# Four staging buffers for the layer-1 root-term stores, with the vector engine's degree, scale and one-hot work reordered around them

A Trainium2 kernel in raw Bass, reviewed for correctness before it was run.

## The reference

~~~python
import numpy as np
import jax
import jax.numpy as jnp
def _softmax(x, axis=-1):
    return jax.nn.softmax(x, axis=axis)
def _gelu(x):
    return jax.nn.gelu(x, approximate=True)
def _silu(x):
    return jax.nn.silu(x)
def _sigmoid(x):
    return jax.nn.sigmoid(x)
def _layernorm(x, axis=-1, eps=1e-05):
    m = jnp.mean(x, axis=axis, keepdims=True)
    v = jnp.var(x, axis=axis, keepdims=True)
    return (x - m) / jnp.sqrt(v + eps)
def _scatter_add(tgt, idx, src, axis=0):
    return tgt.at[idx].add(src)
def _segment_sum(src, seg, n):
    return jax.ops.segment_sum(src, seg, n)
kernel_name = 'mk_gnn_ffn_d1_gnn_r32_8581ef'
def setup_inputs(seed: int=0):
    np.random.seed(seed)
    _w = jnp.asarray
    def _rec_inputs():
        import jax
        import jax.numpy as jnp
        _gk = jax.random.key(seed)
        x = -0.0003713 + 1 * jax.random.normal(jax.random.fold_in(_gk, 1), (3125, 256), jnp.float32)
        src = jax.random.randint(jax.random.fold_in(_gk, 2), (50000,), 0, 3125, jnp.int32)
        dst = jax.random.randint(jax.random.fold_in(_gk, 3), (50000,), 0, 3125, jnp.int32)
        _o = jnp.argsort(dst, stable=True)
        src = src[_o]
        dst = dst[_o]
        return (x, src, dst)
    x, src, dst = _rec_inputs()
    def _L0_gnn_setup():
        import jax, jax.numpy as jnp
        import numpy as np
        N = 50000
        E = 12500
        D_IN = 256
        D_HID = 256
        D_OUT = 256
        def _sage_conv(x, edge_index, W_l, W_r, b):
            src, dst = (edge_index[0], edge_index[1])
            msgs = x[src]
            agg_sum = jax.ops.segment_sum(msgs, dst, num_segments=x.shape[0])
            deg = jax.ops.segment_sum(jnp.ones((edge_index.shape[1],), x.dtype), dst, num_segments=x.shape[0])
            agg = agg_sum / jnp.maximum(deg, 1.0)[:, None]
            return agg @ W_l + x @ W_r + b
        key = jax.random.key(seed)
        ks = jax.random.split(key, 8)
        x = jax.random.normal(ks[0], (N, D_IN), dtype=jnp.float32)
        edge_index = jax.random.randint(ks[1], (2, E), 0, N, dtype=jnp.int64)
        def glorot(k, fan_in, fan_out):
            lim = float(np.sqrt(6.0 / (fan_in + fan_out)))
            return jax.random.uniform(k, (fan_in, fan_out), jnp.float32, -lim, lim)
        return {'x': x, 'edge_index': edge_index, 'W1_l': glorot(ks[2], D_IN, D_HID), 'W1_r': glorot(ks[3], D_IN, D_HID), 'b1': jnp.zeros((D_HID,), jnp.float32), 'W2_l': glorot(ks[4], D_HID, D_OUT), 'W2_r': glorot(ks[5], D_HID, D_OUT), 'b2': jnp.zeros((D_OUT,), jnp.float32)}
    _L0_gnn_all = _L0_gnn_setup()
    _L0_gnn_in = {k: v for k, v in _L0_gnn_all.items() if k in ('W1_l', 'W1_r', 'b1', 'W2_l', 'W2_r', 'b2')}
    del _L0_gnn_all
    def _L0_ffn_setup():
        import jax, jax.numpy as jnp
        import numpy as np
        NUM_EXPERTS = 8
        TOP_K = 2
        B, S, D = (8, 256, 256)
        def _moe(tokens, router_w, w1, b1, w2, b2):
            N = tokens.shape[0]
            E = router_w.shape[0]
            logits = tokens.astype(jnp.float32) @ router_w.astype(jnp.float32).T
            probs = jax.nn.softmax(logits, axis=-1)
            rw, re = jax.lax.top_k(probs, TOP_K)
            if TOP_K > 1:
                rw = rw / jnp.maximum(rw.sum(-1, keepdims=True), 1e-12)
            rw = rw.astype(tokens.dtype)
            combine = jnp.zeros((N, E), tokens.dtype).at[jnp.arange(N)[:, None], re].set(rw)
            out = tokens
            for e in range(E):
                h = jax.nn.gelu(tokens @ w1[e] + b1[e], approximate=False)
                y = h @ w2[e] + b2[e]
                out = out + combine[:, e:e + 1] * y
            return out
        key = jax.random.key(seed)
        ks = jax.random.split(key, 4)
        scale = 1.0 / np.sqrt(D).astype(np.float32)
        return {'input_embeddings': jax.random.normal(ks[0], (B, S, D), jnp.float32), 'router_w': jax.random.normal(ks[1], (NUM_EXPERTS, D), jnp.float32) * scale, 'w1': jax.random.normal(ks[2], (NUM_EXPERTS, D, D), jnp.float32) * scale, 'b1': jnp.zeros((NUM_EXPERTS, D), jnp.float32), 'w2': jax.random.normal(ks[3], (NUM_EXPERTS, D, D), jnp.float32) * scale, 'b2': jnp.zeros((NUM_EXPERTS, D), jnp.float32)}
    _L0_ffn_all = _L0_ffn_setup()
    _L0_ffn_in = {k: v for k, v in _L0_ffn_all.items() if k in ('router_w', 'w1', 'b1', 'w2', 'b2')}
    del _L0_ffn_all
    return {'x': x, 'src': src, 'dst': dst, 'L0_gnn_W1_l': _L0_gnn_in['W1_l'], 'L0_gnn_W1_r': _L0_gnn_in['W1_r'], 'L0_gnn_b1': _L0_gnn_in['b1'], 'L0_gnn_W2_l': _L0_gnn_in['W2_l'], 'L0_gnn_W2_r': _L0_gnn_in['W2_r'], 'L0_gnn_b2': _L0_gnn_in['b2'], 'L0_ffn_router_w': _L0_ffn_in['router_w'], 'L0_ffn_w1': _L0_ffn_in['w1'], 'L0_ffn_b1': _L0_ffn_in['b1'], 'L0_ffn_w2': _L0_ffn_in['w2'], 'L0_ffn_b2': _L0_ffn_in['b2']}
def reference(x, src, dst, L0_gnn_W1_l, L0_gnn_W1_r, L0_gnn_b1, L0_gnn_W2_l, L0_gnn_W2_r, L0_gnn_b2, L0_ffn_router_w, L0_ffn_w1, L0_ffn_b1, L0_ffn_w2, L0_ffn_b2):
    import jax
    import jax.numpy as jnp
    def _L0_gnn_ref(x, edge_index, W1_l, W1_r, b1, W2_l, W2_r, b2):
        import jax, jax.numpy as jnp
        import numpy as np
        N = 50000
        E = 12500
        D_IN = 256
        D_HID = 256
        D_OUT = 256
        def _sage_conv(x, edge_index, W_l, W_r, b):
            src, dst = (edge_index[0], edge_index[1])
            msgs = x[src]
            agg_sum = jax.ops.segment_sum(msgs, dst, num_segments=x.shape[0])
            deg = jax.ops.segment_sum(jnp.ones((edge_index.shape[1],), x.dtype), dst, num_segments=x.shape[0])
            agg = agg_sum / jnp.maximum(deg, 1.0)[:, None]
            return agg @ W_l + x @ W_r + b
        h = _sage_conv(x, edge_index, W1_l, W1_r, b1)
        h = jax.nn.relu(h)
        out = _sage_conv(h, edge_index, W2_l, W2_r, b2)
        return out
    def _L0_ffn_ref(input_embeddings, router_w, w1, b1, w2, b2):
        import jax, jax.numpy as jnp
        import numpy as np
        NUM_EXPERTS = 8
        TOP_K = 2
        B, S, D = (8, 256, 256)
        def _moe(tokens, router_w, w1, b1, w2, b2):
            N = tokens.shape[0]
            E = router_w.shape[0]
            logits = tokens.astype(jnp.float32) @ router_w.astype(jnp.float32).T
            probs = jax.nn.softmax(logits, axis=-1)
            rw, re = jax.lax.top_k(probs, TOP_K)
            if TOP_K > 1:
                rw = rw / jnp.maximum(rw.sum(-1, keepdims=True), 1e-12)
            rw = rw.astype(tokens.dtype)
            combine = jnp.zeros((N, E), tokens.dtype).at[jnp.arange(N)[:, None], re].set(rw)
            out = tokens
            for e in range(E):
                h = jax.nn.gelu(tokens @ w1[e] + b1[e], approximate=False)
                y = h @ w2[e] + b2[e]
                out = out + combine[:, e:e + 1] * y
            return out
        b, s, d = input_embeddings.shape
        tokens = input_embeddings.reshape(b * s, d)
        return _moe(tokens, router_w, w1, b1, w2, b2).reshape(b, s, d)
    edge_index = jnp.stack([src, dst])
    x = x + _L0_gnn_ref(_layernorm(x, axis=-1), edge_index, L0_gnn_W1_l, L0_gnn_W1_r, L0_gnn_b1, L0_gnn_W2_l, L0_gnn_W2_r, L0_gnn_b2)
    x = x + _L0_ffn_ref(_layernorm(x, axis=-1)[None], L0_ffn_router_w, L0_ffn_w1, L0_ffn_b1, L0_ffn_w2, L0_ffn_b2)[0]
    return x
_drawn_inputs = setup_inputs
def setup_inputs(seed=0):
    import zlib
    import numpy as np
    out = dict(_drawn_inputs(seed))
    spreads = {'L0_gnn_b1': (0.0, 0.1),
     'L0_gnn_b2': (0.0, 0.1),
     'L0_ffn_b1': (0.0, 0.378),
     'L0_ffn_b2': (0.0, 0.1)}
    factors = {}
    for name, (base, spread) in spreads.items():
        noise = np.random.default_rng([zlib.crc32(name.encode()), seed]).standard_normal(out[name].shape)
        drawn = base * np.exp(spread * noise) if base else spread * noise
        out[name] = jnp.asarray(drawn.astype(out[name].dtype))
    for name, factor in factors.items():
        out[name] = (out[name] * factor).astype(out[name].dtype)
    return out
~~~

## The kernel before

This version passed the check below.

Parts that the change does not touch are left out, as marked.

~~~python
from contextlib import ExitStack
import concourse.bass as bass
from concourse import mybir
F32 = mybir.dt.float32
F16 = mybir.dt.float16
I32 = mybir.dt.int32
U32 = mybir.dt.uint32
ALU = mybir.AluOpType
ACT = mybir.ActivationFunctionType
AX = mybir.AxisListType
RMAX = bass.bass_isa.ReduceOp.max
P = 128
EPS = 1e-5
EXPONENT_AT = 23
def build(nc, x, src, dst, w1l, w1r, b1, w2l, w2r, b2, router_w, ew1, eb1, ew2, eb2, out):
    N, D = x.shape
    E = src.shape[0]
    KD = D // P
    NT = -(-N // P)
    LAST = N - (NT - 1) * P
    WD = 5
    KEYS = NT * WD
    GW = 8
    HALF = 2
    OF_BANK = 4
    NW = NT * P // WD
    NGROUP = NW // GW
    WPP = P
    NG = NW // WPP
    PARTS = ((0, 3), (3, NG))
    NEED = [-(-(t + 1) * P // (GW * WD)) for t in range(NT)]
    LEAD = 2
    FIRST_GROUPS = NEED[LEAD - 1]
    X_PARTS = ((0, 2), (2, 6), (6, 12), (12, 18), (18, NT - 1), (NT - 1, NT))
    LN_PARTS = ((0, 2), (2, 6), (6, 12), (12, 18), (18, NT))
    DEG_AT = 400
    RUN = 125
    FIRSTS = 4
    CHUNK = FIRSTS * RUN
    NCH = E // CHUNK
    ALL_COLS = 400
    ALL_ROWS = E // ALL_COLS
    AC = NT * P + GW * WD
    SPARE_AT = NT * P
    NE = router_w.shape[0]
    TOPK = 2
    BATCH = 4
    FIRST_OF = (0, 4, 8, 12, 16, 20, 23)
    NB = len(FIRST_OF)
    IN_BATCH = [b - a for a, b in zip(FIRST_OF, FIRST_OF[1:] + (NT,))]
    KEPT = 2 * BATCH
    LAST_AT = (NB - 1) * BATCH + IN_BATCH[-1] - 1
    SUMS = 4
    PAIR = 2 * P
    REGION = N + PAIR + (-(N + PAIR)) % 16
    MAX_PAIRS = (TOPK * N) // PAIR + NE
    UNITS = 4
    MIN_ROUNDS = -(-TOPK * N // (PAIR * UNITS))
    MAX_ROUNDS = -(-MAX_PAIRS // UNITS)
    NTAB = UNITS * MAX_ROUNDS + 4
    MID_BATCH = 3
    XW = D + 8
    COEF, CHOSEN, NODE_ID = D, D + TOPK, D + 2 * TOPK
# ... lines 64 to 66 left out
    with ExitStack() as ctx:
        def sb(name, shape, dt):
            return ctx.enter_context(nc.sbuf_tensor(name, shape, dt))
        def sem(name):
            return ctx.enter_context(nc.semaphore(name))
        bank = [ctx.enter_context(nc.psum_tensor(f"bank{i}", [P, 512], F32)) for i in range(4, 8)]
        counts_ps = ctx.enter_context(nc.psum_tensor("counts_ps", [P, 4, 512], F32))
        z1_dram = nc.dram_tensor("z1_dram", (NT * P, D), F32, kind="Internal").ap()
        z2_dram = nc.dram_tensor("z2_dram", (NT * P, D), F32, kind="Internal").ap()
        y2_dram = nc.dram_tensor("y2_dram", (NT * P, 2 * D), F16, kind="Internal").ap()
        xs_dram = nc.dram_tensor("xs_dram", (NE * REGION + PAIR + TOPK * P, XW), F32, kind="Internal").ap()
# ... lines 78 to 112 left out
        STEP = 4
        STEPS = ALL_COLS // STEP
# ... lines 115 to 219 left out
        FREE_TILES = 2 * KD * D // P
# ... lines 221 to 275 left out
                 "masks", "prefix", "slots", "flag_out", "all_in", "all_free", "all_keys", "all_onehot",
                 "all_counted", "y_free", "z2_last", "all_window", "all_kept", "all_done", "deg_eq", "deg_counted", "all_degrees",
                 "held", "pool_held", "pool_step", "z1_in", "table", "ends", "padded", "zeros", "meta_in",
                 "ew_in", "b1_in", "xe_tr", "xe_t_in", "hid", "ge_in", "ye_ps", "ye_in",
                 "ysum_in", "rdeg_in", "w1_in"]
        S = {n: sem(n) for n in names}
        for n in ("next_in", "wl_in", "wr_in", "w2_in", "b_in", "var1_in", "rstd1_in", "rel_in"):
            S[n] = sem(n)
        x1_in = [sem(f"x1_in{c}") for c in range(len(X_PARTS))]
        z_out = [sem(f"z_out{q}") for q in range(2)]
        DIRECT = 2
        CHUNKS = ((0, 5), (5, 10), (10, 15), (15, 20), (20, NT - DIRECT))
        NQ = len(CHUNKS)
        y2_in = [sem(f"y2_in{c}") for c in range(NQ)]
        chain = sem("dve_chain")
        chunk_in = [sem(f"chunk_in{q}") for q in range(2)]
        run_in = [sem(f"run_in{q}") for q in range(2)]
        scattered = [sem(f"scattered{q}") for q in range(2)]
        xe_in = [sem(f"xe_in{s}") for s in range(2)]
        ye_out = [sem(f"ye_out{u}") for u in range(UNITS)]
        block = ctx.enter_context(nc.Block(no_gpsimd_drain=True))
        runs_src = src[0:E].rearrange("(p c) -> p c", c=RUN)
        runs_dst = dst[0:E].rearrange("(p c) -> p c", c=RUN)
        chunks = dst.rearrange("(p c) -> p c", c=CHUNK)
        runs_of_dst = dst.rearrange("(p c) -> p c", c=RUN)
        nrm_of = (nrm[:, :], xt[:, :])
        nrm_t_of = (nrm_t[:, :], zi[:, :])
        z_of = (zt[:, :], yo[:, :].bitcast(F32))
        out_of = (bank[1], bank[3])
        turned_of = (bank[0], bank[2])
        sizes = [(hi - lo) * WPP for lo, hi in PARTS]
        key_at = (counts_ps[0:RUN, 0, 0:sizes[0]], counts_ps[0:RUN, 3, 0:sizes[1]])
        lo_at = (counts_ps[0:RUN, 1, 0:sizes[0]], counts_ps[0:RUN, 3, sizes[1]:2 * sizes[1]])
        rel_at = (counts_ps[0:RUN, 2, 0:sizes[0]], counts_ps[0:RUN, 2, 0:sizes[1]])
        def tile_rows(ap, t):
            return ap[bass.ds(t * P, P), :]
        def all_z1(engine):
            for q in range(2):
                engine.wait_ge(z_out[q], 16 * len(range(q, NT, 2)))
        def groups_of(t):
            return range(NEED[t + LEAD - 1], NEED[t + LEAD]) if t + LEAD < NT else range(0)
        def pad_experts(engine, of):
            engine.wait_ge(S["ends"], 1)
            engine.wait_ge(S["zeros"], 1)
            for e in of:
                end = engine.value_load(end_i[0:1, e:e + 1], min_val=e * REGION, max_val=e * REGION + N)
                engine.dma_start(xs_dram[bass.ds(end, PAIR), :].rearrange("(h p) n -> p h n", p=P),
                                 pad_t.rearrange("p (h n) -> p h n", h=1).to_broadcast((P, 2, XW))
                                 ).then_inc(S["padded"], 16)
        @block.sync
        def _(sp):
# ... lines 327 to 338 left out
            weights(w2_early, w2l, "w2_in")
            for b, v in ((b1b, b1), (b2b, b2)):
                sp.dma_start(b[:, :], v.rearrange("(a n) -> a n", a=1).to_broadcast((P, D))).then_inc(S["b_in"], 16)
            for c in range(2, len(X_PARTS) - 1):
                x_part(c)
            sp.wait_ge(S["pad_ok"], 1)
            sp.dma_start(yx[0:LAST, NT - 1, :], x[(NT - 1) * P:N, :]).then_inc(x1_in[-1], 16)
            for t in range(NT):
                sp.wait_ge(S["z1_in"], t + 1)
                sp.dma_start(z1_dram[t * P:(t + 1) * P, :], z_of[t % 2]).then_inc(z_out[t % 2], 16)
            sp.wait_ge(S["flag_out"], 1)
            with sp.If(sp.value_load(flag_i[0:1, 0:1], min_val=0, max_val=1) == 1):
                sp.wait_ge(S["projected"], NT)
                sp.wait_ge(S["adj_in"], FIRST_GROUPS)
                sp.dma_start(edge_i, dst.rearrange("(p c) -> p c", c=ALL_COLS)).then_inc(S["all_in"], 16)
                sp.wait_ge(S["all_free"], 1)
                sp.dma_start(edge_i, src.rearrange("(p c) -> p c", c=ALL_COLS)).then_inc(S["all_in"], 16)
                sp.wait_ge(S["all_done"], 1)
            sp.wait_ge(S["projected"], NT)
            sp.dma_start(w[:, :, 0:D], w2l.rearrange("(k p) n -> p k n", p=P)).then_inc(S["w_in"], 16)
            sp.dma_start(w[:, :, D:2 * D], w2r.rearrange("(k p) n -> p k n", p=P)).then_inc(S["w_in"], 16)
            all_z1(sp)
            sp.dma_start(zi[:, :], z1_dram[0:P, :]).then_inc(S["z_in"], 16)
            sp.dma_start(xt[:, :], x[0:P, :]).then_inc(S["x_in"], 16)
            def root_rows(t):
                sp.wait_ge(S["h_in"], t)
                sp.dma_start(zi[:, :], tile_rows(z1_dram, t)).then_inc(S["z_in"], 16)
            def rows_out(t):
                sp.wait_ge(S["yz_in"], t + 1 + NT)
                sp.dma_start(tile_rows(z2_dram, t), zt[:, :]).then_inc(S["y2_out"], 16)
                sp.dma_start(tile_rows(y2_dram, t), yo[:, :]).then_inc(S["y2_out"], 16)
            with sp.Fori(0, NT - DIRECT) as t:
                root_rows(t + 1)
# ... lines 372 to 387 left out
            with sp.Fori(0, NE) as e:
# ... lines 389 to 393 left out
                sp.dma_start(ew1_sb[:, bass.ds(e, 1), :].rearrange("p a (k n) -> p (a k) n", n=D),
                             ew1[bass.ds(e, 1), :, :].rearrange("a (k p) n -> p (a k) n", p=P)
                             ).then_inc(S["ew_in"], 16)
                sp.dma_start(ew(eb2_sb, e, 0), eb2[bass.ds(e, 1), :].to_broadcast((P, D))).then_inc(S["ew_in"], 16)
            with sp.Fori(FREE_TILES + NE, NT - 2) as t:
                node_tile(t)
# ... lines 400 to 417 left out
            for q in range(2):
                sp.wait_ge(scattered[q], 16 * TOPK * len(range(q, NT, 2)))
            load_rows(first_row, 0)
            load_rows(row_of(1), 1)
# ... lines 422 to 439 left out
        def _(pool):
            g = nc.gpsimd
            g.iota(wstart, [[WD, NW]], base=0, channel_multiplier=0).then_inc(S["iota"], 1)
            g.iota(wlo_i, [[WD * WPP, NG]], base=-1, channel_multiplier=WD).then_inc(S["iota"], 1)
            g.iota(iota_4[:, :, :], [[1, P], [0, HALF]], base=1, channel_multiplier=0,
                   allow_small_or_imprecise_dtypes=True).then_inc(S["iota"], 1)
            pool.wait_ge(S["consts"], 1)
            g.affine_select(out=ident[:, :], in_=ident[:, :], compare_op=ALU.not_equal, fill=1.0, base=0,
                            pattern=[[-1, P]], channel_multiplier=1).then_inc(S["iota"], 1)
            def root_of(c):
                at = slice(*LN_PARTS[c])
                pool.wait_ge(S["var1_in"], c + 1)
                g.tensor_tensor(ln_scale[:, at], veps[:, at], minus_half[:, at], ALU.pow).then_inc(S["pool_step"], 1)
                pool.wait_ge(S["pool_step"], c + 1)
                g.tensor_tensor(ln_bias[:, at], ln_scale[:, at], nmean[:, at], ALU.mult).then_inc(S["rstd1_in"], 1)
            def run_gathers(part):
                pool.wait_ge(S["start_ix"], part + 1)
                for k in range(*PARTS[part]):
                    for r, v in ((run_d, runs_dst), (run_s, runs_src)):
                        g.indirect_dma_start(r[:, k, :], None, v,
                                             bass.IndirectOffsetOnAxis(ap=start_u[:, k:k + 1], axis=1)
                                             ).then_inc(run_in[part], 16)
            root_of(0)
            root_of(1)
# ... lines 464 to 489 left out
            g.affine_select(out=tri, in_=tri, compare_op=ALU.is_gt, fill=0.0, base=0,
                            pattern=[[1, P]], channel_multiplier=-1).then_inc(S["iota"], 1)
            def root(t):
                pool.wait_ge(S["var_in"], t + 1)
                g.tensor_tensor(stat[:, 8:9], stat[:, 9:10], stat[:, 10:11], ALU.pow).then_inc(S["rstd_in"], 1)
# ... lines 495 to 505 left out
            for u in range(UNITS):
                for h in range(2):
                    at = NE * REGION + (2 * u + h) * (PAIR // 8)
                    pool.dma_start(xs_dram[at:at + PAIR // 8, :], pad_t[0:PAIR // 8, :]).then_inc(ye_out[u], 16)
            pool.sem_inc(S["tok_free"], KEPT)
            to_scatter = [(t0 + q, j) for j, t0 in enumerate(FIRST_OF) for q in range(IN_BATCH[j])]
# ... lines 512 to 548 left out
        def group_counts(pe, group, slot):
# ... lines 550 to 558 left out
            last.then_inc(S["counted"], 1)
        def group_keep(act, group, at):
            act.wait_ge(S["counted"], group + 1)
            nc.scalar.activation(
                adj[:, :, bass.ds(at, GW * WD)].rearrange("p b (h d) -> p b h d", d=WD),
                counts_ps[:, 2 * (group % 2):2 * (group % 2) + 2, :].rearrange("p g (w c) -> p (g w) c", w=OF_BANK)
                [:, :, 0:KEYS].rearrange("p h (b d) -> p b h d", d=WD),
                ACT.Copy).then_inc(S["adj_in"], 1)
        @block.vector
        def _(dve):
# ... lines 569 to 571 left out
            def link(ins):
                count[0] += 1
                ins.then_inc(chain, 1)
                dve.wait_ge(chain, base[0] + count[0])
            v.memset(ident[:, :], 0.0).then_inc(S["consts"], 1)
            v.memset(one_h[:, :], 1.0)
            v.memset(ones[:, :], 1.0).then_inc(S["consts"], 1)
            v.memset(minus_half, -0.5)
            v.memset(flag[:, :], 0.0)
            v.memset(yx[:, NT - 1, :], 0.0).then_inc(S["pad_ok"], 1)
            v.memset(stat[:, 10:11], -0.5)
            def moments(lo, hi):
                for q, (a, b) in enumerate(X_PARTS):
                    if a < hi and b > lo:
                        dve.wait_ge(x1_in[q], 16)
                for t in range(lo, hi):
                    last = v.bn_stats(bn[:, t, :], yx[:, t, :])
                return last
            def stats(c, begun=0):
                lo, hi = LN_PARTS[c]
                link(moments(lo + begun, hi))
                for t in range(lo, hi):
                    last = v.bn_aggr(mv[:, t, :], bn[:, t, :])
                link(last)
                v.tensor_scalar(nmean[:, lo:hi], mv[:, lo:hi, 0:1].rearrange("p t a -> p (t a)"), -1.0, None, ALU.mult)
                v.tensor_scalar(veps[:, lo:hi], mv[:, lo:hi, 1:2].rearrange("p t a -> p (t a)"), EPS, None, ALU.add
                                ).then_inc(S["var1_in"], 1)
            def split_y(t, out_, scale, bias=None, root_to=zt[:, :], of=bank[1]):
                dve.wait_ge(S["hi_in"], t + 1)
                last = v.scalar_tensor_tensor(out_[0], of[:, 0:D], scale, out_[1], ALU.mult, ALU.subtract)
                if bias is not None:
# ... lines 603 to 610 left out
            def split(t):
                split_y(t, yrow(t), s1, of=out_of[t % 2])
            def power_of_two(q):
                b = scl[:, 6 + q:7 + q]
                link(v.tensor_scalar(b, b, 1e-30, None, ALU.max))
# ... lines 616 to 619 left out
                link(v.tensor_scalar(scl_i[:, 10 + q:11 + q], scl_i[:, 4 + q:5 + q], EXPONENT_AT, None,
                                     ALU.logical_shift_left))
            def starts(part):
                lo, hi = PARTS[part]
                dve.wait_ge(chunk_in[part], 16 * (hi - lo))
                for k in range(lo, hi):
                    ins = v.tensor_scalar(cless[:, k, :], crow[:, k, :], wlo_m[:, k:k + 1], None, ALU.is_le)
# ... lines 627 to 631 left out
                v.tensor_copy(start_u[:, lo:hi], start_f[:, lo:hi]).then_inc(S["start_ix"], 1)
            def places(part):
                lo, hi = PARTS[part]
                g_ = slice(lo, hi)
                dve.wait_ge(run_in[part], 32 * (hi - lo))
                for k in range(lo, hi):
                    v.tensor_scalar(rel[:, k, :], run_d[:, k, :], wlo_m[:, k:k + 1], None, ALU.subtract)
# ... lines 639 to 641 left out
                link(v.tensor_scalar(lo1[:, g_], lo_i[:, g_], 1.0, None, ALU.add))
            def keys(part):
                lo, hi = PARTS[part]
                g_ = slice(lo, hi)
                link(v.scalar_tensor_tensor(key_f[:, g_], blk_i[:, g_], float(WD), rel[:, g_], ALU.mult, ALU.add))
                link(v.scalar_tensor_tensor(valid[:, g_], rel[:, g_], float(WD), inside[:, g_], ALU.is_le, ALU.mult))
                v.tensor_tensor(key1[:, g_], key_f[:, g_], valid[:, g_], ALU.mult).then_inc(S["keys"], 1)
                v.scalar_tensor_tensor(flag[0:WPP, 2 + lo:2 + hi], rel[:, g_, RUN - 1:RUN].rearrange("p g a -> p (g a)"),
                                       float(WD), not_end[:, g_], ALU.is_le, ALU.mult).then_inc(S["flag_in"], 1)
            def turned_keys(part):
                lo, hi = PARTS[part]
                m, at = (hi - lo) * WPP, lo * WPP
                dve.wait_ge(S["keys_tr"], part + 1)
                v.tensor_copy(key_t[0:RUN, at:at + m], key_at[part])
                v.tensor_copy(lo_t[0:RUN, at:at + m], lo_at[part])
            stats(0)
            dve.wait_ge(S["edges_in"], 16)
            link(v.tensor_copy(dchunk_f, dchunk))
            dve.wait_ge(S["iota"], 3)
            for j in range(FIRSTS):
                last = v.tensor_scalar(below[:, j, :], wstart, dchunk_f[:, j * RUN:j * RUN + 1], None, ALU.is_gt)
            last.then_inc(S["first_ge"], 1)
            stats(1)
            v.tensor_copy(wlo_m, wlo_i)
            dve.wait_ge(S["wnorm"], 1)
            v.tensor_reduce(scl[:, 0:1], counts_ps[:, 0, 0:D], AX.X, ALU.max).then_inc(S["wsum"], 1)
            dve.wait_ge(S["wroot"], 1)
            link(v.tensor_scalar(scl[:, 6:7], scl[:, 8:9], float(D) ** 0.5, None, ALU.mult))
            power_of_two(0)
            v.memset(stat[:, 11:12], 0.0).then_inc(S["scaled"], 1)
            dve.wait_ge(S["firsts"], 1)
            link(v.tensor_scalar(row_f, counts_ps[0:WPP, 3, 0:NG], -1.0, 0.0, ALU.add, ALU.max))
            v.tensor_copy(row_u, row_f).then_inc(S["chunk_ix"], 1)
            split(0)
            dve.wait_ge(S["next_in"], 16)
# ... lines 677 to 691 left out
            link(v.tensor_tensor(b1sq, b1b[:, :], b1b[:, :], ALU.mult))
            dve.wait_ge(S["wnorm"], 2)
            v.tensor_reduce(scl[:, 1:2], counts_ps[:, 0, 0:D], AX.X, ALU.add)
            v.tensor_reduce(scl[:, 2:3], counts_ps[:, 1, 0:D], AX.X, ALU.add)
            split(5)
            v.tensor_reduce(scl[:, 3:4], counts_ps[:, 2, 0:D], AX.X, ALU.max)
            v.tensor_reduce(scl[:, 4:5], b1sq, AX.X, ALU.add).then_inc(S["wsum"], 1)
            stats(3, 3)
            split(6)
            moments(LN_PARTS[4][0], LN_PARTS[4][0] + 4)
            dve.wait_ge(S["wroot"], 2)
            root = scl[:, 8:13]
            link(v.tensor_scalar(scl[:, 7:8], root[:, 1:2], root[:, 2:3], float(D) ** 0.5, ALU.add, ALU.mult))
            link(v.tensor_scalar(scl[:, 7:8], scl[:, 7:8], root[:, 4:5], root[:, 3:4], ALU.add, ALU.mult))
            power_of_two(1)
            split(7)
            stats(4, 4)
            split(8)
            places(0)
            split(9)
            keys(0)
            split(10)
            places(1)
            split(11)
            keys(1)
            split(12)
            turned_keys(0)
            split(13)
            split(14)
            turned_keys(1)
            split(15)
            dve.wait_ge(S["rel_in"], 2)
            v.tensor_tensor(deg_eq, rel_t.rearrange("p (w a) -> p w a", a=1).to_broadcast((RUN, NW, WD)),
                            iota_4[0:RUN, 0:WD, 0:1].rearrange("p d a -> p a d").to_broadcast((RUN, NW, WD)),
                            ALU.is_equal).then_inc(S["deg_eq"], 1)
            split(16)
            for q in range(FIRST_GROUPS):
                group_onehots(dve, q, q % 2)
                split(17 + q)
                if q == 3:
                    dve.wait_ge(S["flag_all"], 1)
                    link(v.tensor_reduce(flag_all[:, 7:8], flag_all[:, 0:2 + NG], AX.X, ALU.max))
                    v.tensor_copy(flag_i[:, 0:1], flag_all[:, 7:8]).then_inc(S["flag_out"], 1)
            for t in range(17 + FIRST_GROUPS, NT):
# ... lines 736 to 739 left out
            with dve.If(dve.value_load(flag_i[0:1, 0:1], min_val=0, max_val=1) == 1):
                n = [0]
                def then(ins, at=0):
                    n[0] += 1
                    ins.then_inc(S["all_keys"], 1)
                    dve.wait_ge(S["all_keys"], at + n[0])
                dve.wait_ge(S["projected"], NT)
                all_z1(dve)
# ... lines 748 to 771 left out
                            dve.wait_ge(S["all_counted"], wi * STEPS + i * 2 + (q + 1))
                            for c in range(STEP):
                                col = (i * 2 + q) * STEP + c
                                v.tensor_scalar(all_src[:, q, c, :], all_iota,
                                                edge_lo[:, bass.ds(col, 1)], None, ALU.is_equal)
                                last = v.tensor_scalar(all_key[:, q, c, :], all_iota[:, 0:KEYS],
                                                       edge_key[:, bass.ds(col, 1)], None, ALU.is_equal)
                            last.then_inc(S["all_onehot"], 1)
                dve.wait_ge(S["all_degrees"], NT)
            dve.wait_ge(S["deg_counted"], 1)
            link(v.tensor_scalar(rdeg1[:, :], bank[2][:, DEG_AT:DEG_AT + NT], 1.0, None, ALU.max))
            link(v.reciprocal(rdeg[:, :], rdeg1[:, :]))
            link(v.tensor_scalar(rdeg1[:, :], rdeg[:, :], i1, None, ALU.mult))
            dve.sem_inc(S["rdeg_in"], 1)
            def root_rows(t):
                dve.wait_ge(S["z_in"], 16 * (t + 1))
                link(v.tensor_tensor(zi[:, :], zi[:, :], b1b[:, :], ALU.add))
            def hidden_rows(t):
                dve.wait_ge(S["agg"], t + 1)
                d, of = rdeg1[:, t:t + 1], bank[3 - t % 2]
                link(v.scalar_tensor_tensor(zi[:, :], of[:, 0:D], d, zi[:, :], ALU.mult, ALU.add))
                dve.wait_ge(S["nrm_tr"], t + NT)
                v.scalar_tensor_tensor(nrm[:, :], of[:, D:2 * D], d, zi[:, :], ALU.mult, ALU.add
                                       ).then_inc(S["h_in"], 1)
            def phase2_split(t):
                if t == 0:
                    all_z1(dve)
                else:
                    dve.wait_ge(S["y2_out"], 32 * t)
                split_y(t + NT, (yo[:, 0:D], yo[:, D:2 * D]), s2, b2b[:, :])
            for t in range(NT):
                groups = list(groups_of(t))
                if t > 0:
                    hidden_rows(t - 1)
                for group in groups[:1]:
                    if group > FIRST_GROUPS:
                        group_onehots(dve, group, group % 2)
                if 2 <= t < NT - DIRECT + 2:
                    phase2_split(t - 2)
                for group in groups[1:]:
                    group_onehots(dve, group, group % 2)
                root_rows(t)
            hidden_rows(NT - 1)
            dve.wait_ge(S["y2_out"], 32 * (NT - DIRECT))
            for t, root_to in zip(range(NT - DIRECT, NT), (zt[:, :], uo)):
                split_y(t + NT, yrow(t), s2, b2b[:, :], root_to)
            dve.wait_ge(S["counted"], NGROUP)
            dve.wait_ge(S["projected"], 2 * NT)
            link(v.memset(node, 0.0))
            for j, n in enumerate(IN_BATCH):
                last = v.memset(node[:, j * BATCH:j * BATCH + n], 1.0)
# ... lines 823 to 830 left out
            v.tensor_scalar(pad_t[:, NODE_ID:NODE_ID + 1], meta[:, 0:1, NODE_ID - D:NODE_ID - D + 1]
                            .rearrange("p t c -> p (t c)"), float(NT * P), None, ALU.add).then_inc(S["zeros"], 1)
            link(v.tensor_copy(iota_e, iota_ei))
            link(v.tensor_scalar(base_e, iota_e, float(REGION), None, ALU.mult))
            link(v.tensor_scalar(rdeg[:, :], rdeg[:, :], i2, None, ALU.mult))
            dve.sem_inc(S["sums_free"], 1)
            def x2_and_var(t):
# ... lines 838 to 842 left out
                else:
                    dve.wait_ge(S["u_ready"], t)
                v.tensor_tensor(zt[:, :], zi[:, :], xt[:, :], ALU.add).then_inc(S["zx_taken"], 1)
                dve.wait_ge(S["zx_taken"], t + 1)
                dve.wait_ge(S["agg"], t + 1 + NT)
# ... lines 848 to 856 left out
            def norm_and_sum(t):
# ... lines 858 to 863 left out
                if not alone:
                    dve.wait_ge(S["u_out"], t * 16)
                v.tensor_tensor(uo, zt[:, :], tok[k][:, 0:D], ALU.add).then_inc(S["u_ready"], 1)
            def each(a, n):
                return a.rearrange("p (t a) -> p t a", a=1).to_broadcast((P, a.shape[1], n))
# ... lines 869 to 987 left out
            def result(i, n, u):
# ... lines 989 to 996 left out
                v.tensor_tensor(ysum[s], y_ps[s], ew(eb2_sb, e, 0).rearrange("p (h n) -> p h n", h=1)
                                .to_broadcast((P, 2, D)), ALU.add).then_inc(S["ysum_in"], 1)
            def keep_w1(i, s):
                e = dve.value_load(tab_ei[0:1, bass.ds(i, 1)], min_val=0, max_val=NE - 1)
# ... lines 1001 to 1015 left out
        def _(pe):
            te = nc.tensor
            pe.wait_ge(S["consts"], 2)
            def norms(q):
                for k in range(KD):
# ... lines 1021 to 1030 left out
            def project_x(t):
                pe.wait_ge(S["nrm_t_in"], t + 1)
                if t >= 2:
                    pe.wait_ge(S["yz_in"], t - 1)
                    pe.wait_ge(S["z1_in"], t - 1)
                for k in range(KD):
                    last = te.matmul(out_of[t % 2][:, :], nrm_t_of[t % 2][:, k * P:(k + 1) * P], w[:, k, :],
                                     start=(k == 0), stop=(k == KD - 1))
                last.then_inc(S["projected"], 1)
            def turn_keys(part):
                lo, hi = PARTS[part]
                pe.wait_ge(S["keys"], part + 1)
                if part == 1:
                    pe.wait_ge(S["rel_in"], 1)
                for to, a in ((rel_at[part], rel), (key_at[part], key1), (lo_at[part], lo1)):
                    for k in range(lo, hi):
                        last = te.transpose(to[:, (k - lo) * WPP:(k - lo + 1) * WPP], a[:, k, :], ident[:, :])
                last.then_inc(S["keys_tr"], 1)
            def first_chunks():
                pe.wait_ge(S["first_ge"], 1)
                for k in range(NG):
                    for j in range(FIRSTS):
                        last = te.matmul(counts_ps[0:WPP, 3, k:k + 1], below[:, j, k * WPP:(k + 1) * WPP],
                                         one_h[0:NCH, :], start=(j == 0), stop=(j == FIRSTS - 1))
                last.then_inc(S["firsts"], 1)
            def degrees():
                pe.wait_ge(S["deg_eq"], 1)
                pe.wait_ge(S["nrm_t_in"], 20)
                deg_flat = deg_eq.rearrange("p w d -> p (w d)")
                for t in range(NT):
                    last = te.matmul(bank[2][:, DEG_AT + t:DEG_AT + t + 1], deg_flat[:, t * P:(t + 1) * P], one_h[0:RUN, :],
                                     start=True, stop=True)
                last.then_inc(S["deg_counted"], 1)
            def counts(group):
                if group >= 2:
                    pe.wait_ge(S["adj_in"], group - 1)
                else:
                    pe.wait_ge(S["rel_in"], 2)
                group_counts(pe, group, group % 2)
            pe.wait_ge(S["iota"], 4)
            turn(0)
            pe.wait_ge(S["wsq"], 1)
            norms(0).then_inc(S["wnorm"], 1)
            turn(1)
            pe.wait_ge(S["wl_in"], 16)
            pe.wait_ge(S["wr_in"], 16)
            for t in range(NT):
# ... lines 1078 to 1086 left out
                if t == 1:
                    pe.wait_ge(S["wsq"], 3)
                    norms(1)
                    norms(2).then_inc(S["wnorm"], 1)
                if t == 11:
                    turn_keys(0)
# ... lines 1093 to 1100 left out
            def project(t):
# ... lines 1102 to 1106 left out
                last.then_inc(S["projected"], 1)
            def aggregate(t, to, between={}, ready=None, freed=()):
                for b in range(NT):
                    if ready is not None:
# ... lines 1111 to 1117 left out
            def last_tiles_in(b):
                if b == NT - 1:
                    pe.wait_ge(S["yz_in"], NT)
                    pe.wait_ge(S["z1_in"], NT)
            def phase2(t, freed=()):
                pe.wait_ge(S["adj_in"], NEED[t])
# ... lines 1124 to 1140 left out
            with pe.If(pe.value_load(flag_i[0:1, 0:1], min_val=0, max_val=1) == 1):
                pe.wait_ge(S["adj_in"], FIRST_GROUPS)
                pe.sem_inc(S["all_counted"], 2)
                with pe.Fori(0, NW) as wi:
# ... lines 1145 to 1154 left out
                    te.matmul(counts_ps[:, 0, 0:KEYS], zero_h, all_iota[:, 0:KEYS], start=False, stop=True
                              ).then_inc(S["all_window"], 1)
                pe.wait_ge(S["all_kept"], NW + 1)
                with pe.Fori(0, NT) as t:
                    for b in range(NT):
# ... lines 1160 to 1162 left out
            pe.wait_ge(S["yz_in"], NT - 1)
            pe.wait_ge(S["z1_in"], NT - 1)
            phase2(0)
            pe.wait_ge(S["rdeg_in"], 1)
            for t in range(1, NT - 1):
                phase2(t)
# ... lines 1169 to 1206 left out
            for t in range(1, NT):
                if t > 1:
                    pe.wait_ge(S["sums_free"], max(1, t - SUMS + 2))
                between = {}
                if t >= 2:
# ... lines 1212 to 1263 left out
        def _(act):
# ... lines 1265 to 1275 left out
            def turn_x(t):
                act.wait_ge(S["nrm_tr"], t + 1)
                if t >= 2:
                    act.wait_ge(S["projected"], t - 1)
                a.activation(nrm_t_of[t % 2], turned_of[t % 2][:, 0:D], ACT.Copy).then_inc(S["nrm_t_in"], 1)
            def turn(t, func):
                act.wait_ge(S["nrm_tr"], t + 1)
                act.wait_ge(S["projected"], t)
                a.activation(nrm_t[:, :], bank[0][:, 0:D], func).then_inc(S["nrm_t_in"], 1)
            def high(t, to, scale, of=bank[1]):
                act.wait_ge(S["projected"], t + 1)
                a.activation(to, of[:, 0:D], ACT.Copy, scale=scale).then_inc(S["hi_in"], 1)
            def outputs(t):
                act.wait_ge(S["projected"], t + 1)
                if t >= 2:
                    act.wait_ge(z_out[t % 2], 16 * (t // 2))
                a.activation(z_of[t % 2], out_of[t % 2][:, D:2 * D], ACT.Copy).then_inc(S["z1_in"], 1)
                high(t, y[:, t, D:2 * D], scl_i[:, 8:9].bitcast(F32), out_of[t % 2])
            def turned_rel(part):
                lo, hi = PARTS[part]
                m = (hi - lo) * WPP
                act.wait_ge(S["keys_tr"], part + 1)
                a.activation(rel_t[:, lo * WPP:lo * WPP + m], rel_at[part], ACT.Copy).then_inc(S["rel_in"], 1)
            square(0, w[:, :, 0:D], "wl_in")
            norm_x(0)
            norm_x(1)
            turn_x(0)
            turn_x(1)
            act.wait_ge(S["wsum"], 1)
            a.activation(scl[:, 8:9], scl[:, 0:1], ACT.Sqrt).then_inc(S["wroot"], 1)
            square(1, w[:, :, D:2 * D], "wr_in")
            square(2, w2_early, "w2_in")
            act.wait_ge(S["scaled"], 1)
            for t in range(NT):
                if t > 0:
                    outputs(t - 1)
                if 1 < t < NT - 1:
                    turn_x(t + 1)
                if t + 2 < NT:
                    norm_x(t + 2)
                if t == 1:
                    turn_x(2)
                if t == 6:
                    act.wait_ge(S["wsum"], 2)
                    a.activation(scl[:, 9:13], scl[:, 1:5], ACT.Sqrt).then_inc(S["wroot"], 1)
                if t == 13:
                    turned_rel(0)
                if t == 15:
                    turned_rel(1)
                if t == 20:
                    act.wait_ge(S["deg_counted"], 1)
                if t >= 20:
                    group_keep(act, t - 20, (t - 20) * GW * WD)
# ... lines 1329 to 1333 left out
            with act.If(flagged == 1):
                act.sem_inc(S["all_kept"], 1)
                with act.Fori(0, NW) as wi:
                    act.wait_ge(S["all_window"], wi + 1)
                    a.activation(adj[:, :, bass.ds(wi * WD, WD)],
                                 counts_ps[:, 0, 0:KEYS].rearrange("p (b d) -> p b d", d=WD), ACT.Copy
                                 ).then_inc(S["all_kept"], 1)
                act.wait_ge(S["all_kept"], NW + 1)
                act.sem_inc(S["all_done"], 1)
            def high2(t):
# ... lines 1344 to 1368 left out
            for t in range(NT - DIRECT, NT):
# ... lines 1370 to 1372 left out
                act.wait_ge(S["yz_in"], t + 1 + NT)
                act.dma_start(z2_dram[t * P:(t + 1) * P, :], zt[:, :] if t < NT - 1 else uo).then_inc(S["z2_last"], 16)
            act.wait_ge(S["y2_out"], 32 * (NT - DIRECT))
            act.wait_ge(S["h_in"], NT)
            act.dma_start(zi[:, :], z2_dram[0:P, :]).then_inc(S["z_in"], 16)
            def phase3(t):
                act.wait_ge(S["nrm_tr"], t + 1 + 2 * NT)
                a.activation(nrm_t[:, :], bank[0][:, 0:D], ACT.Copy).then_inc(S["nrm_t_in"], 1)
            def powers(j):
                act.wait_ge(S["top"], j + 1)
# ... lines 1383 to 1393 left out
            def turn_rows(i, s):
                act.wait_ge(S["xe_tr"], i + 1)
                a.activation(xe_t[s], xt_ps[s], ACT.Copy).then_inc(S["xe_t_in"], 1)
            def gelu(i, s):
                e = act.value_load(tab_ei[0:1, bass.ds(i, 1)], min_val=0, max_val=NE - 1)
# ... lines 1399 to 1422 left out
_INS = ["x", "src", "dst", "L0_gnn_W1_l", "L0_gnn_W1_r", "L0_gnn_b1", "L0_gnn_W2_l", "L0_gnn_W2_r", "L0_gnn_b2",
        "L0_ffn_router_w", "L0_ffn_w1", "L0_ffn_b1", "L0_ffn_w2", "L0_ffn_b2"]
def kernel(**inputs):
# ... lines 1426 to 1431 left out
    for name in _INS:
        a = _np.ascontiguousarray(inputs[name])
        arrays[f"in_{name}"] = a
        args.append(nc.dram_tensor(f"in_{name}", a.shape, _mybir.dt.from_np(a.dtype), kind="ExternalInput").ap())
    out = nc.dram_tensor("out_0", arrays["in_x"].shape, F32, kind="ExternalOutput").ap()
# ... lines 1437 to 1441 left out
~~~

## The change

The change shortens stalls in the first projection phase. The root-term tiles rotate through four staging buffers for the first twelve tiles, borrowing the one-hot space before the edge windows need it, and then go back to two. The degree comparison is split by part. The weight-norm reduction moves into the second statistics pass, and the second power-of-two scale moves later. A dummy `Sqrt` loads the activation table early, and in the aggregation loop the next group's one-hots are built before the vector engine waits for the previous aggregate.

~~~diff
--- before.py
+++ after.py
@@ -281,9 +281,9 @@
         S = {n: sem(n) for n in names}
         for n in ("next_in", "wl_in", "wr_in", "w2_in", "b_in", "var1_in", "rstd1_in", "rel_in"):
             S[n] = sem(n)
         x1_in = [sem(f"x1_in{c}") for c in range(len(X_PARTS))]
-        z_out = [sem(f"z_out{q}") for q in range(2)]
+        z_out = [sem(f"z_out{q}") for q in range(4)]
         DIRECT = 2
         CHUNKS = ((0, 5), (5, 10), (10, 15), (15, 20), (20, NT - DIRECT))
         NQ = len(CHUNKS)
         y2_in = [sem(f"y2_in{c}") for c in range(NQ)]
@@ -299,20 +299,25 @@
         chunks = dst.rearrange("(p c) -> p c", c=CHUNK)
         runs_of_dst = dst.rearrange("(p c) -> p c", c=RUN)
         nrm_of = (nrm[:, :], xt[:, :])
         nrm_t_of = (nrm_t[:, :], zi[:, :])
-        z_of = (zt[:, :], yo[:, :].bitcast(F32))
+        z_of = (zt[:, :], yo[:, :].bitcast(F32)) + tuple(onehots[:, 2 * D * q:2 * D * (q + 1)].bitcast(F32) for q in range(2))
+        WIDE = 12
         out_of = (bank[1], bank[3])
         turned_of = (bank[0], bank[2])
         sizes = [(hi - lo) * WPP for lo, hi in PARTS]
         key_at = (counts_ps[0:RUN, 0, 0:sizes[0]], counts_ps[0:RUN, 3, 0:sizes[1]])
         lo_at = (counts_ps[0:RUN, 1, 0:sizes[0]], counts_ps[0:RUN, 3, sizes[1]:2 * sizes[1]])
         rel_at = (counts_ps[0:RUN, 2, 0:sizes[0]], counts_ps[0:RUN, 2, 0:sizes[1]])
         def tile_rows(ap, t):
             return ap[bass.ds(t * P, P), :]
+        def z_buffer(t):
+            return t % 4 if t < WIDE else t % 2
+        def z_stores(q, t):
+            return 16 * sum(z_buffer(n) == q for n in range(t))
         def all_z1(engine):
-            for q in range(2):
-                engine.wait_ge(z_out[q], 16 * len(range(q, NT, 2)))
+            for q in range(4):
+                engine.wait_ge(z_out[q], z_stores(q, NT))
         def groups_of(t):
             return range(NEED[t + LEAD - 1], NEED[t + LEAD]) if t + LEAD < NT else range(0)
         def pad_experts(engine, of):
             engine.wait_ge(S["ends"], 1)
@@ -344,9 +349,9 @@
             sp.wait_ge(S["pad_ok"], 1)
             sp.dma_start(yx[0:LAST, NT - 1, :], x[(NT - 1) * P:N, :]).then_inc(x1_in[-1], 16)
             for t in range(NT):
                 sp.wait_ge(S["z1_in"], t + 1)
-                sp.dma_start(z1_dram[t * P:(t + 1) * P, :], z_of[t % 2]).then_inc(z_out[t % 2], 16)
+                sp.dma_start(z1_dram[t * P:(t + 1) * P, :], z_of[z_buffer(t)]).then_inc(z_out[z_buffer(t)], 16)
             sp.wait_ge(S["flag_out"], 1)
             with sp.If(sp.value_load(flag_i[0:1, 0:1], min_val=0, max_val=1) == 1):
                 sp.wait_ge(S["projected"], NT)
                 sp.wait_ge(S["adj_in"], FIRST_GROUPS)
@@ -586,11 +591,16 @@
                         dve.wait_ge(x1_in[q], 16)
                 for t in range(lo, hi):
                     last = v.bn_stats(bn[:, t, :], yx[:, t, :])
                 return last
-            def stats(c, begun=0):
+            def largest_sum():
+                dve.wait_ge(S["wnorm"], 1)
+                v.tensor_reduce(scl[:, 0:1], counts_ps[:, 0, 0:D], AX.X, ALU.max).then_inc(S["wsum"], 1)
+            def stats(c, begun=0, between=None):
                 lo, hi = LN_PARTS[c]
                 link(moments(lo + begun, hi))
+                if between is not None:
+                    between()
                 for t in range(lo, hi):
                     last = v.bn_aggr(mv[:, t, :], bn[:, t, :])
                 link(last)
                 v.tensor_scalar(nmean[:, lo:hi], mv[:, lo:hi, 0:1].rearrange("p t a -> p (t a)"), -1.0, None, ALU.mult)
@@ -653,19 +663,24 @@
                 m, at = (hi - lo) * WPP, lo * WPP
                 dve.wait_ge(S["keys_tr"], part + 1)
                 v.tensor_copy(key_t[0:RUN, at:at + m], key_at[part])
                 v.tensor_copy(lo_t[0:RUN, at:at + m], lo_at[part])
+            def window_degrees(part):
+                at = slice(PARTS[part][0] * WPP, PARTS[part][1] * WPP)
+                n = sizes[part]
+                dve.wait_ge(S["rel_in"], part + 1)
+                v.tensor_tensor(deg_eq[:, at, :], rel_t[:, at].rearrange("p (w a) -> p w a", a=1).to_broadcast((RUN, n, WD)),
+                                iota_4[0:RUN, 0:WD, 0:1].rearrange("p d a -> p a d").to_broadcast((RUN, n, WD)),
+                                ALU.is_equal).then_inc(S["deg_eq"], 1)
             stats(0)
             dve.wait_ge(S["edges_in"], 16)
             link(v.tensor_copy(dchunk_f, dchunk))
             dve.wait_ge(S["iota"], 3)
             for j in range(FIRSTS):
                 last = v.tensor_scalar(below[:, j, :], wstart, dchunk_f[:, j * RUN:j * RUN + 1], None, ALU.is_gt)
             last.then_inc(S["first_ge"], 1)
-            stats(1)
+            stats(1, between=largest_sum)
             v.tensor_copy(wlo_m, wlo_i)
-            dve.wait_ge(S["wnorm"], 1)
-            v.tensor_reduce(scl[:, 0:1], counts_ps[:, 0, 0:D], AX.X, ALU.max).then_inc(S["wsum"], 1)
             dve.wait_ge(S["wroot"], 1)
             link(v.tensor_scalar(scl[:, 6:7], scl[:, 8:9], float(D) ** 0.5, None, ALU.mult))
             power_of_two(0)
             v.memset(stat[:, 11:12], 0.0).then_inc(S["scaled"], 1)
@@ -698,13 +713,8 @@
             v.tensor_reduce(scl[:, 4:5], b1sq, AX.X, ALU.add).then_inc(S["wsum"], 1)
             stats(3, 3)
             split(6)
             moments(LN_PARTS[4][0], LN_PARTS[4][0] + 4)
-            dve.wait_ge(S["wroot"], 2)
-            root = scl[:, 8:13]
-            link(v.tensor_scalar(scl[:, 7:8], root[:, 1:2], root[:, 2:3], float(D) ** 0.5, ALU.add, ALU.mult))
-            link(v.tensor_scalar(scl[:, 7:8], scl[:, 7:8], root[:, 4:5], root[:, 3:4], ALU.add, ALU.mult))
-            power_of_two(1)
             split(7)
             stats(4, 4)
             split(8)
             places(0)
@@ -716,15 +726,20 @@
             keys(1)
             split(12)
             turned_keys(0)
             split(13)
+            window_degrees(0)
             split(14)
             turned_keys(1)
             split(15)
-            dve.wait_ge(S["rel_in"], 2)
-            v.tensor_tensor(deg_eq, rel_t.rearrange("p (w a) -> p w a", a=1).to_broadcast((RUN, NW, WD)),
-                            iota_4[0:RUN, 0:WD, 0:1].rearrange("p d a -> p a d").to_broadcast((RUN, NW, WD)),
-                            ALU.is_equal).then_inc(S["deg_eq"], 1)
+            window_degrees(1)
+            dve.wait_ge(S["wroot"], 2)
+            root = scl[:, 8:13]
+            link(v.tensor_scalar(scl[:, 7:8], root[:, 1:2], root[:, 2:3], float(D) ** 0.5, ALU.add, ALU.mult))
+            link(v.tensor_scalar(scl[:, 7:8], scl[:, 7:8], root[:, 4:5], root[:, 3:4], ALU.add, ALU.mult))
+            power_of_two(1)
+            for q in range(2, 4):
+                dve.wait_ge(z_out[q], z_stores(q, NT))
             split(16)
             for q in range(FIRST_GROUPS):
                 group_onehots(dve, q, q % 2)
                 split(17 + q)
@@ -777,13 +792,14 @@
                                 last = v.tensor_scalar(all_key[:, q, c, :], all_iota[:, 0:KEYS],
                                                        edge_key[:, bass.ds(col, 1)], None, ALU.is_equal)
                             last.then_inc(S["all_onehot"], 1)
                 dve.wait_ge(S["all_degrees"], NT)
-            dve.wait_ge(S["deg_counted"], 1)
-            link(v.tensor_scalar(rdeg1[:, :], bank[2][:, DEG_AT:DEG_AT + NT], 1.0, None, ALU.max))
-            link(v.reciprocal(rdeg[:, :], rdeg1[:, :]))
-            link(v.tensor_scalar(rdeg1[:, :], rdeg[:, :], i1, None, ALU.mult))
-            dve.sem_inc(S["rdeg_in"], 1)
+            def node_degrees():
+                dve.wait_ge(S["deg_counted"], 1)
+                link(v.tensor_scalar(rdeg1[:, :], bank[2][:, DEG_AT:DEG_AT + NT], 1.0, None, ALU.max))
+                link(v.reciprocal(rdeg[:, :], rdeg1[:, :]))
+                link(v.tensor_scalar(rdeg1[:, :], rdeg[:, :], i1, None, ALU.mult))
+                dve.sem_inc(S["rdeg_in"], 1)
             def root_rows(t):
                 dve.wait_ge(S["z_in"], 16 * (t + 1))
                 link(v.tensor_tensor(zi[:, :], zi[:, :], b1b[:, :], ALU.add))
             def hidden_rows(t):
@@ -800,17 +816,19 @@
                     dve.wait_ge(S["y2_out"], 32 * t)
                 split_y(t + NT, (yo[:, 0:D], yo[:, D:2 * D]), s2, b2b[:, :])
             for t in range(NT):
                 groups = list(groups_of(t))
-                if t > 0:
-                    hidden_rows(t - 1)
                 for group in groups[:1]:
                     if group > FIRST_GROUPS:
                         group_onehots(dve, group, group % 2)
+                if t > 0:
+                    hidden_rows(t - 1)
                 if 2 <= t < NT - DIRECT + 2:
                     phase2_split(t - 2)
                 for group in groups[1:]:
                     group_onehots(dve, group, group % 2)
+                if t == 0:
+                    node_degrees()
                 root_rows(t)
             hidden_rows(NT - 1)
             dve.wait_ge(S["y2_out"], 32 * (NT - DIRECT))
             for t, root_to in zip(range(NT - DIRECT, NT), (zt[:, :], uo)):
@@ -1053,9 +1071,9 @@
                         last = te.matmul(counts_ps[0:WPP, 3, k:k + 1], below[:, j, k * WPP:(k + 1) * WPP],
                                          one_h[0:NCH, :], start=(j == 0), stop=(j == FIRSTS - 1))
                 last.then_inc(S["firsts"], 1)
             def degrees():
-                pe.wait_ge(S["deg_eq"], 1)
+                pe.wait_ge(S["deg_eq"], len(PARTS))
                 pe.wait_ge(S["nrm_t_in"], 20)
                 deg_flat = deg_eq.rearrange("p w d -> p (w d)")
                 for t in range(NT):
                     last = te.matmul(bank[2][:, DEG_AT + t:DEG_AT + t + 1], deg_flat[:, t * P:(t + 1) * P], one_h[0:RUN, :],
@@ -1286,17 +1304,20 @@
                 act.wait_ge(S["projected"], t + 1)
                 a.activation(to, of[:, 0:D], ACT.Copy, scale=scale).then_inc(S["hi_in"], 1)
             def outputs(t):
                 act.wait_ge(S["projected"], t + 1)
-                if t >= 2:
-                    act.wait_ge(z_out[t % 2], 16 * (t // 2))
-                a.activation(z_of[t % 2], out_of[t % 2][:, D:2 * D], ACT.Copy).then_inc(S["z1_in"], 1)
+                q = z_buffer(t)
+                if t >= 4:
+                    act.wait_ge(z_out[q], z_stores(q, t))
+                a.activation(z_of[q], out_of[t % 2][:, D:2 * D], ACT.Copy).then_inc(S["z1_in"], 1)
                 high(t, y[:, t, D:2 * D], scl_i[:, 8:9].bitcast(F32), out_of[t % 2])
             def turned_rel(part):
                 lo, hi = PARTS[part]
                 m = (hi - lo) * WPP
                 act.wait_ge(S["keys_tr"], part + 1)
                 a.activation(rel_t[:, lo * WPP:lo * WPP + m], rel_at[part], ACT.Copy).then_inc(S["rel_in"], 1)
+            act.wait_ge(S["consts"], 2)
+            a.activation(scl[:, 15:16], ones[:, 0:1], ACT.Sqrt)
             square(0, w[:, :, 0:D], "wl_in")
             norm_x(0)
             norm_x(1)
             turn_x(0)
@@ -1314,9 +1335,9 @@
                 if t + 2 < NT:
                     norm_x(t + 2)
                 if t == 1:
                     turn_x(2)
-                if t == 6:
+                if t == 10:
                     act.wait_ge(S["wsum"], 2)
                     a.activation(scl[:, 9:13], scl[:, 1:5], ACT.Sqrt).then_inc(S["wroot"], 1)
                 if t == 13:
                     turned_rel(0)
~~~

## The check

The check is the build for the chip, then a run in the instruction-level simulator with its race detector on. The run must end, and the outputs must be finite and agree with the reference within bounds. The ways it can end:

A. it passes
B. a data race: two accesses to the same memory (SBUF, PSUM or DRAM) that nothing orders, a PSUM bank conflict among them
C. a semaphore race: a wait that different increments can meet, or an increment or clear that is not ordered with a wait and can change what the wait sees
D. deadlock or hang: instructions wait on each other for ever, whether the build finds the cycle, the simulator stops, or the run times out
E. NaN or inf turns up in an output or on the way
F. wrong values: finite, but they differ from the reference by more than the check allows
G. a read of memory that was never written or still holds another tile's data, or an access out of bounds
H. the build refuses the kernel: no space, an operand or instruction that the hardware rules do not allow, or a check of the builder such as low-precision accumulation
I. the chip stops the program with an error

## The review, before the run

Numbers used: NT = 25, NW = 640, FIRST_GROUPS = 7, `sizes` = (384, 256), NEED = 4, 7, 10, 13, 16, 20, …

**Staging buffers (least trust).** `z_buffer` gives tiles 0–11 to buffers 0–3 in turn, and tiles 12–24 to buffers 0 and 1.
- Buffer 0 holds 0, 4, 8, 12, 14, …, 24, which is ten stores. Buffer 1 holds nine; buffers 2 and 3 hold three each. The total is 25.
- `all_z1` waits for 160, 144, 48 and 48, which are exactly these counts.
- In `outputs`, t = 4 waits for 16 (tile 0). t = 12 waits for 48 (0, 4, 8). t = 13 waits for 48 (1, 5, 9). t = 24 waits for 144.
- Each wait covers every earlier store from that buffer, so at most one DMA per semaphore is in flight and no partial count can satisfy a wait.
- SP stores and increments through the same `z_buffer(t)`.

**Buffers 2 and 3 inside `onehots`.** They take 1024 half-precision columns. Their last tiles are 10 and 11. The vector engine waits for 48 on both before `split(16)`, and `group_onehots(dve, 0, 0)` follows. By then `split(15)` has waited for `hi_in` 16, so ACT has passed `outputs(11)` and no cycle forms. The exposure is that the `onehots` declaration and its views are not shown. An early temporary still live there at `outputs(2)` would race.

**`zt` and `yo` in phase 2.** `phase2_split(0)` calls `all_z1(dve)`, which now uses the new totals. Hidden ACT code must use the same helper; an old literal such as 192 on `z_out[1]` would never be met.

**Degree split.** `window_degrees(0)` needs `rel_in` 1, from `turned_rel(0)` at ACT t = 13. `split(13)` already needs ACT t = 14. Part 1 needs `rel_in` 2, the same wait at the same place as before. The slices 0:384 and 384:640 cover `deg_eq`. PE waits `len(PARTS)` = 2, matching two increments. Part 0 is now written before `turn_keys(1)` is known to be finished. That matters only if `deg_eq` overlays `rel`, `key1` or `lo1`. The ACT wait on `deg_counted` before `group_keep` suggests an overlay on `adj` instead.

**`largest_sum` inside `stats(1)`.** `wnorm` 1 needs PE `turn(0)`, `norm_x(0)` and `stats(0)`, and nothing from `stats(1)`. PE does not reuse counts bank 0 until `turn_keys(0)`, which waits for `keys` from the vector engine. `wlo_m` is still followed by a `link`.

**Later scale.** ACT raises `wroot` to 2 at t = 10, after `wsum` 2, which the vector engine raises after `split(5)`. The vector engine waits for it after `split(15)`. The second scale is first used in phase 2, behind `h_in`, which follows the linked `power_of_two(1)`.

**Loop reorder.** At t = 1, group 10 reuses the slot of group 8, and PE counts group 8 alongside `phase2(0)`. In general the slot's previous group belongs to `groups_of(t - 1)`. The old order waited for `agg` ≥ t before doing any of this, so PE finished that tile without work from vector iteration t. The new order needs no more, provided those counts sit in the `between` steps of `phase2(t - 1)`. `zi` is still produced by `root_rows(t - 1)` before `hidden_rows(t - 1)`.

**`node_degrees`.** It runs after groups 8 and 9 at t = 0. Those need only counts 6 and 7, and `phase2(0)` does not wait for `rdeg_in`. PE first rewrites `bank[2]` in `phase2(1)`, behind `pe.wait_ge(S["rdeg_in"], 1)`. During the read PE's output is `bank[3]`, so the bank × quadrant collision in the Trainium skill's "PSUM — Partial Sum Buffer" does not arise. `rdeg1` is linked before `hidden_rows(0)`.

**Dummy `Sqrt`.** `ones` is ordered by `consts` 2. Column 15 of `scl` has no visible reader; the tile must have 16 columns. Two more semaphores are inside the 256 on the core, of which some are reserved.

**Numerics.** The arithmetic is unchanged; only its order moves.

A 0.75, B 0.11, C 0.01, D 0.06, E 0.01, F 0.02, G 0.01, H 0.02, I 0.01.

Forecast: A

## The result

The version passed the check. It also gave the right result on a Trainium2 chip.

## Which parts matter

Each of these was run through the same check:

- the change without its part at lines 1290 to 1318 (from `if t >= 2:`) of the kernel before: read memory that it had not written, or went out of bounds ("RuntimeError: Attempt to read data for sbuf tensor onehots (id: 13) accessed memory that's uninitialized")

## Why

**Producer and store must use one buffer map.** ACT writes `z_of[q]` with `q = z_buffer(t)`, and SP stores `z_of[z_buffer(t)]` after `sp.wait_ge(S["z1_in"], t + 1)`.

The run without the part from line 1290 breaks this agreement. ACT goes back to `z_of[t % 2]` while SP keeps the four-way map. Tiles 0 and 1 agree. At tile 2 ACT fills `zt`, but SP stores buffer 2, which lies in `onehots`. The simulator reports "accessed memory that's uninitialized" for `onehots`, as that predicts. The message names no instruction. That part also held the dummy `Sqrt` and the move from `t == 6` to `t == 10`, but neither explains an unwritten `onehots`.

**Reuse of each buffer.** `act.wait_ge(z_out[q], z_stores(q, t))` counts all earlier stores from the same buffer: 16 at tile 4, 48 at tiles 12 and 13, and 144 at tile 24. The final totals of 160, 144, 48 and 48 are what `all_z1` waits for. Keeping the old totals (208 and 192 on the first two) would wait for increments that never come (not run).

**Giving the one-hot space back.** `dve.wait_ge(z_out[q], z_stores(q, NT))` for buffers 2 and 3 stands before `split(16)` and the first `group_onehots`. It orders the vector writes after the DMA reads of tiles 10 and 11.

The size of `WIDE` matters too. With 19 or more, tile 18 would use buffer 2. The vector engine would stand at the wait on `z_out[2]`, ahead of `split(16)` in its code. PE would stand in `project_x(18)` at `pe.wait_ge(S["yz_in"], t - 1)`, which needs 17 and so `split(16)`, if each split adds one. That is a cycle (not run). Twelve leaves room.

**Moving ACT's step of the second scale required moving the vector engine's wait.** ACT now raises `wroot` to 2 at t = 10, after `outputs(9)`, which needs ten projections. `project_x(9)` waits for `yz_in` 8, which includes `split(7)`. Had the vector engine kept `dve.wait_ge(S["wroot"], 2)` before `split(7)`, it would wait for ACT, ACT for PE, and PE for that later split: a deadlock (not run). The new place after `split(15)` is past it, and `split(15)` already needs ACT at t = 16.

**Degree parts.** `window_degrees` writes 0:384 and 384:640 and increments `deg_eq` once each. `pe.wait_ge(S["deg_eq"], len(PARTS))` asks for both. A wait for 1 would be met by part 0 alone (not run).

**`largest_sum` inside `stats(1)`.** `wnorm` 1 rests on `wsq` 1 and on tile 0, which belongs to `stats(0)`. Nothing printed on that path needs the `var1_in` increment that ends `stats(1)`.

**Aggregation loop.** At t = 0 `node_degrees` now follows groups 8 and 9. PE's printed wait for `rdeg_in` comes after `phase2(0)`, so that tile can finish first. The reordered one-hots need counts from the previous tile's groups.

**Not settled.** Where those counts sit in `phase2`, and what `deg_eq` overlays, stand in omitted lines. The passing run with the race detector shows that no fault came of either, but it does not show which line orders them. No run isolates the loop reorder, the degree split or the scale move.

## On a chip

This version also gave the right result on a Trainium2 chip. One such run does not cover every timing: the Trainium skill's "PSUM — Partial Sum Buffer" says that a bank collision is raised when two engines touch a bank and quadrant at once, so order rests on the waits in the code. How often the kernel was run on the chip is not shown.

## The review in hindsight

The forecast was right. The step that decided it was the count per buffer, together with "SP stores and increments through the same `z_buffer(t)`". The run with ACT's side of that map left out failed with a read of unwritten `onehots`, as the loss of that agreement predicts.

The doubt about "An early temporary still live there at `outputs(2)`" was fair on the code printed; the passing run with the race detector reported no such race.

One check stopped short. On the later scale the review confirmed the new order but did not say why the vector engine's wait had to move once ACT's step did. With `wroot` 2 at ACT t = 10, the old vector wait before `split(7)` would have closed a cycle through `project_x(9)`. The remark that `deg_eq` seems to lie over `adj` was a guess, marked as a suggestion, and no run confirms it.

## What to carry to other kernels

When a ring of staging buffers changes size, derive the producer's target, the store's source, the semaphore and all totals from one function of the tile; the run that left one side on the old map read memory nobody had written. Where the ring borrows space, look for a wait on the store's completion before the owner writes again: the Trainium skill's "DMA: Bandwidth & Descriptors" says that only the full semaphore count means the data has landed.
